# Second-half scheduling of the shared `misc` PSUM bank: router operand, query operand, logits and maxima reordered across PE, DVE and ACT

A Trainium2 kernel in raw Bass, reviewed for correctness before it was run.

## The reference

~~~python
import numpy as np
import jax
import jax.numpy as jnp
def _softmax(x, axis=-1):
    return jax.nn.softmax(x, axis=axis)
def _gelu(x):
    return jax.nn.gelu(x, approximate=True)
def _silu(x):
    return jax.nn.silu(x)
def _sigmoid(x):
    return jax.nn.sigmoid(x)
def _layernorm(x, axis=-1, eps=1e-05):
    m = jnp.mean(x, axis=axis, keepdims=True)
    v = jnp.var(x, axis=axis, keepdims=True)
    return (x - m) / jnp.sqrt(v + eps)
def _scatter_add(tgt, idx, src, axis=0):
    return tgt.at[idx].add(src)
def _segment_sum(src, seg, n):
    return jax.ops.segment_sum(src, seg, n)
kernel_name = 'mk_seq_preln_d1_jaxref_r8_f59ed2'
def setup_inputs(seed: int=0):
    np.random.seed(seed)
    _w = jnp.asarray
    def _L0_attn_setup():
        import jax, jax.numpy as jnp
        import numpy as np
        NUM_HEADS = 16
        def _stablemax3_s(x):
            pos = 1.0 + x * (1.0 + 0.5 * x * (1.0 + x / 3.0))
            neg = 1.0 / (1.0 - x * (1.0 - 0.5 * x * (1.0 - x / 3.0)))
            return jnp.where(x >= 0, pos, neg)
        def stablemax3(logits, axis=-1):
            logits = logits - jnp.max(logits, axis=axis, keepdims=True)
            s = _stablemax3_s(logits)
            return s / jnp.sum(s, axis=axis, keepdims=True)
        key = jax.random.key(seed)
        k1, k2, k3 = jax.random.split(key, 3)
        B, S, D = (2, 256, 128)
        x = jax.random.normal(k1, (B, S, D), dtype=jnp.float32)
        w_qkv = jax.random.normal(k2, (3 * D, D), dtype=jnp.float32) * 0.02
        w_out = jax.random.normal(k3, (D, D), dtype=jnp.float32) * 0.02
        b_out = jnp.zeros((D,), dtype=jnp.float32)
        return {'x': x, 'w_qkv': w_qkv, 'w_out': w_out, 'b_out': b_out}
    _L0_attn_in = _L0_attn_setup()
    def _L0_ffn_setup():
        import jax, jax.numpy as jnp
        import numpy as np
        B, S, D, F, E, K = (4, 256, 128, 512, 4, 2)
        key = jax.random.key(seed)
        k = jax.random.split(key, 6)
        x = jax.random.normal(k[0], (B, S, D), jnp.float32)
        router_w = jax.random.normal(k[1], (D, E), jnp.float32) * D ** (-0.5)
        router_b = jnp.zeros((E,), jnp.float32)
        w1 = jax.random.normal(k[2], (E, D, F), jnp.float32) * 0.02
        w3 = jax.random.normal(k[3], (E, D, F), jnp.float32) * 0.02
        w2 = jax.random.normal(k[4], (E, F, D), jnp.float32) * 0.02
        return {'x': x, 'router_w': router_w, 'router_b': router_b, 'w1': w1, 'w3': w3, 'w2': w2}
    _L0_ffn_in = _L0_ffn_setup()
    _d = {'L0_attn_x': _L0_attn_in['x'], 'L0_attn_w_qkv': _L0_attn_in['w_qkv'], 'L0_attn_w_out': _L0_attn_in['w_out'], 'L0_attn_b_out': _L0_attn_in['b_out'], 'L0_ffn_router_w': _L0_ffn_in['router_w'], 'L0_ffn_router_b': _L0_ffn_in['router_b'], 'L0_ffn_w1': _L0_ffn_in['w1'], 'L0_ffn_w3': _L0_ffn_in['w3'], 'L0_ffn_w2': _L0_ffn_in['w2']}
    _x0 = _d['L0_attn_x']
    _d['L0_attn_x'] = jax.random.normal(jax.random.fold_in(jax.random.key(seed), 1), (32, 256, 128), dtype=_x0.dtype)
    del _x0
    return _d
def reference(L0_attn_x, L0_attn_w_qkv, L0_attn_w_out, L0_attn_b_out, L0_ffn_router_w, L0_ffn_router_b, L0_ffn_w1, L0_ffn_w3, L0_ffn_w2):
    def _L0_attn_ref(x, w_qkv, w_out, b_out):
        import jax, jax.numpy as jnp
        import numpy as np
        NUM_HEADS = 16
        def _stablemax3_s(x):
            pos = 1.0 + x * (1.0 + 0.5 * x * (1.0 + x / 3.0))
            neg = 1.0 / (1.0 - x * (1.0 - 0.5 * x * (1.0 - x / 3.0)))
            return jnp.where(x >= 0, pos, neg)
        def stablemax3(logits, axis=-1):
            logits = logits - jnp.max(logits, axis=axis, keepdims=True)
            s = _stablemax3_s(logits)
            return s / jnp.sum(s, axis=axis, keepdims=True)
        B, S, D = x.shape
        H = NUM_HEADS
        hd = D // H
        scale = hd ** (-0.5)
        qkv = x @ w_qkv.T
        qkv = qkv.reshape(B, S, 3, H, hd)
        qkv = jnp.transpose(qkv, (2, 0, 3, 1, 4))
        q, k, v = (qkv[0], qkv[1], qkv[2])
        attn = jnp.einsum('bhsd,bhtd->bhst', q, k) * scale
        attn = stablemax3(attn, axis=-1)
        out = jnp.einsum('bhst,bhtd->bhsd', attn, v)
        out = jnp.transpose(out, (0, 2, 1, 3)).reshape(B, S, D)
        return out @ w_out.T + b_out
    def _L0_ffn_ref(x, router_w, router_b, w1, w3, w2):
        import jax, jax.numpy as jnp
        import numpy as np
        B, S, D, F, E, K = (4, 256, 128, 512, 4, 2)
        b, s, d = x.shape
        T = b * s
        e = router_w.shape[1]
        xf = x.reshape(T, d)
        logits = xf @ router_w + router_b
        probs = jax.nn.softmax(logits, axis=-1)
        top_p, top_i = jax.lax.top_k(probs, K)
        top_p = top_p / jnp.sum(top_p, axis=-1, keepdims=True)
        gates = jnp.zeros((T, e), xf.dtype).at[jnp.arange(T)[:, None], top_i].add(top_p)
        h = jax.nn.silu(jnp.einsum('td,edf->etf', xf, w1)) * jnp.einsum('td,edf->etf', xf, w3)
        expert_out = jnp.einsum('etf,efd->etd', h, w2)
        out = jnp.einsum('te,etd->td', gates, expert_out)
        return out.reshape(b, s, d)
    x = L0_attn_x
    x = x + _L0_attn_ref(_layernorm(x, axis=-1), L0_attn_w_qkv, L0_attn_w_out, L0_attn_b_out)
    x = x + _L0_ffn_ref(_layernorm(x, axis=-1), L0_ffn_router_w, L0_ffn_router_b, L0_ffn_w1, L0_ffn_w3, L0_ffn_w2)
    return x
_drawn_inputs = setup_inputs
def setup_inputs(seed=0):
    import zlib
    import numpy as np
    out = dict(_drawn_inputs(seed))
    spreads = {'L0_attn_b_out': (0.0, 0.1), 'L0_ffn_router_b': (0.0, 0.8)}
    factors = {'L0_attn_w_qkv': 8.0,
     'L0_attn_w_out': 8.0,
     'L0_ffn_router_w': 8.0,
     'L0_ffn_w1': 6.373,
     'L0_ffn_w3': 6.343,
     'L0_ffn_w2': 6.352}
    for name, (base, spread) in spreads.items():
        noise = np.random.default_rng([zlib.crc32(name.encode()), seed]).standard_normal(out[name].shape)
        drawn = base * np.exp(spread * noise) if base else spread * noise
        out[name] = jnp.asarray(drawn.astype(out[name].dtype))
    for name, factor in factors.items():
        out[name] = (out[name] * factor).astype(out[name].dtype)
    return out
~~~

## The kernel before

This version passed the check below.

Parts that the change does not touch are left out, as marked.

~~~python
import concourse.bass as bass
from concourse import mybir
from contextlib import ExitStack
def attention_then_experts_kernel(nc: bass.Bass, x: bass.AP, w_qkv: bass.AP, w_out: bass.AP, b_out: bass.AP,
                                  router_w: bass.AP, router_b: bass.AP, w1: bass.AP, w3: bass.AP, w2: bass.AP,
                                  out: bass.AP):
    F32 = mybir.dt.float32
    F32R = mybir.dt.float32r
    ALU = mybir.AluOpType
    ACT = mybir.ActivationFunctionType
    AX = mybir.AxisListType
    B, S, D = x.shape
    E, _, F = w1.shape
    H = 16
    HD = D // H
    SCALE = float(HD) ** -0.5
    EPS = 1e-5
    C = S // 128
    G = H // 4
    FB = F // 128
    NB = E * FB
    U = G * C
    HALF = 64
    MROW = 124
    STEP = HALF // HD
    GP = H // 2
    UP = NB // 2
    scratch = nc.dram_tensor("qk_scratch", [4, 128, S], F32).ap()
    gate_scratch = nc.dram_tensor("gate_scratch", [128, C * E], F32).ap()
# ... lines 30 to 32 left out
    with ctx:
        def sb(name, shape, dt=F32):
            return ctx.enter_context(nc.sbuf_tensor(name, shape, dt))
        def sem(name):
            return ctx.enter_context(nc.semaphore(name))
# ... lines 38 to 100 left out
        sc = ctx.enter_context(nc.psum_tensor("sc", [128, 2, 4 * S], F32))
        up = ctx.enter_context(nc.psum_tensor("up", [128, 2, 2 * S], F32))
        up_b, up_a = up[:, 0, :], up[:, 1, :]
        pv = ctx.enter_context(nc.psum_tensor("pv", [128, 2, S], F32))
        misc = ctx.enter_context(nc.psum_tensor("misc", [128, 512], F32))
# ... lines 106 to 127 left out
        xnT_full = sem("xnT_full")
        xnT_ok = sem("xnT_ok")
        qk_full = sem("qk_full")
        qk_out = sem("qk_out")
        qk_hi_ok = sem("qk_hi_ok")
        qk_ok = sem("qk_ok")
        v_full = sem("v_full")
        v_ok = sem("v_ok")
        qk_stored = sem("qk_stored")
        stacked = [sem(f"stacked{i}") for i in range(2)]
        s_full = sem("s_full")
        s_used = sem("s_used")
        mT_full = sem("mT_full")
        mx_hi_ok = sem("mx_hi_ok")
        mx_ok = sem("mx_ok")
        m_ok = sem("m_ok")
        ones_in = [sem(f"ones_in{i}") for i in range(2)]
        m_stacked = [sem(f"m_stacked{i}") for i in range(2)]
# ... lines 146 to 159 left out
        xn2T_full = sem("xn2T_full")
        xn2_out = sem("xn2_out")
        xn2_hi_ok = sem("xn2_hi_ok")
        xn2_lo_ok = sem("xn2_lo_ok")
        lg_full = sem("lg_full")
        lg_ok = sem("lg_ok")
        shift_ok = sem("shift_ok")
        exp_ok = sem("exp_ok")
# ... lines 168 to 181 left out
        STACKED = 16 * 12
        RANK = 2 + E.bit_length() - 1
        GATE = 4
# ... lines 185 to 209 left out
        def _(sp):
# ... lines 211 to 230 left out
            def batch_at(t, offset):
                return bass.AP(t.tensor, offset, [[D, 128], [128 * D, C], [1, D]])
            def first_half(i, off):
                n = no(i, off)
# ... lines 235 to 239 left out
                if has(i, off + 2):
                    after(sp, xn_ok, xn_used)
                    sp.dma_start(x_in[:], batch_at(x, x_from)).then_inc(x_loaded, 16)
                if isinstance(i, int) and n == -2:
                    other_weights()
                if has(i, off - 2):
# ... lines 246 to 249 left out
                if has(i, off + 1):
# ... lines 251 to 256 left out
                    sp.wait_ge(qk_stored, stored_qk)
                    if isinstance(i, int) and 0 <= n + 1 < 2:
                        sp.wait_ge(blank[par], 2)
                    for r, part in enumerate((0, 0, 2, 2)):
                        if isinstance(i, int) and n == -1:
                            continue
                        sp.dma_start(q_stack[par][r::STEP, :, :].bitcast(F32),
                                     scratch[part].rearrange("(g e) t -> e g t", g=GP)).then_inc(stacked[par], 16)
                    for r, part in enumerate((1, 3, 1, 3)):
                        of_head = scratch[part].rearrange("(g j d) t -> j d g t", g=GP, j=2)
                        for j in range(2):
                            sp.dma_start(k_pad[par][HALF * j + r:HALF * (j + 1):STEP, :, j, :].bitcast(F32),
                                         of_head[j]).then_inc(stacked[par], 16)
                    if isinstance(i, int) and 0 <= n + 1 < 2:
                        for j in range(2):
                            sp.dma_start(k_pad[par][MROW + 2 * j:MROW + 2 * j + 2, :, j, :].bitcast(F32),
# ... lines 273 to 276 left out
            def second_half(i, off):
# ... lines 278 to 281 left out
                if has(i, off + 1):
                    par = (off + 1) % 2
                    sp.wait_ge(m_ok, m_split_at)
                    sp.dma_start(q_stack[par][MROW:, :, :].bitcast(F32), m_split[:]).then_inc(m_stacked[par], 16)
                if has(i, off - 2):
# ... lines 287 to 298 left out
        def _(pool):
            nc.gpsimd.memset(ident[:], 0.0).then_inc(consts_ok, 1)
            nc.gpsimd.memset(earlier[:], 1.0).then_inc(consts_ok, 1)
            nc.gpsimd.memset(eps_all[:], EPS)
# ... lines 303 to 306 left out
            pool.wait_ge(consts_ok, 3)
            nc.gpsimd.affine_select(out=ident[:], in_=ident[:], compare_op=ALU.not_equal, fill=1.0, base=0,
                                    pattern=[[-1, 128]], channel_multiplier=1).then_inc(ident_ok, 1)
            nc.gpsimd.affine_select(out=earlier[:], in_=earlier[:], compare_op=ALU.is_ge, fill=0.0, base=-1,
# ... lines 311 to 319 left out
            def first_half(i, off):
                if has(i, off + 1):
# ... lines 322 to 327 left out
                    nc.gpsimd.tensor_tensor(qk_split[:, 1, :], qk[:], qk_split[:, 0, :].bitcast(F32),
                                            ALU.subtract).then_inc(qk_ok, 1)
                if isinstance(i, int) and no(i, off) == -1:
                    blank_stacks(pool, 1)
                if has(i, off - 2):
# ... lines 333 to 336 left out
            def second_half(i, off):
                lo, hi = (0 if has(i, off - 1) else C), (2 * C if has(i, off + 2) else C)
                if lo < hi:
                    n = no(i, off)
# ... lines 341 to 349 left out
                if lo < hi:
# ... lines 351 to 360 left out
                    if has(i, off + 2):
                        after(pool, xnT_full, n + 2)
                    nc.gpsimd.tensor_tensor(rstd[:, s], rstd0[:, s], newton[:, s], ALU.mult).then_inc(rstd_ok, 1)
                    nc.gpsimd.drain()
                    for t in range(lo, hi):
                        dst, src = ((xn2[:, t, :], y_acc[(off - 1) % 2][:, t, :]) if t < C
                                    else (xn[:, t - C, :], x_in[:, t - C, :]))
                        ins = nc.gpsimd.tensor_scalar(dst, src, mean_var[:, t, 0:1], rstd[:, t:t + 1], ALU.subtract,
                                                      ALU.mult)
                        if t == C - 1:
                            ins.then_inc(xn2_ok, 1)
                        if t == 2 * C - 1:
                            ins.then_inc(xn_ok, 1)
                if has(i, off - 1):
                    m = no(i, off) - 1
                    pool.wait_ge(xn2_out, m + 1)
                    after(pool, b_full, UP * m)
                    nc.gpsimd.tensor_tensor(xn2_hi[:], xn2_T[:], zero[:].to_broadcast([128, S]),
# ... lines 379 to 392 left out
                    while j:
                        pool.wait_ge(rank_step, RANK * m + step)
                        dst = above[:, :, :, 0:j] if j > 1 else rank[:].unsqueeze(3)
                        nc.gpsimd.tensor_tensor(dst, above[:, :, :, 0:j], above[:, :, :, j:2 * j],
                                                ALU.add).then_inc(rank_step, 1)
                        j, step = j // 2, step + 1
                if isinstance(i, int) and no(i, off) == 0:
                    pool.wait_ge(ld_bias, 16 * 3)
                if has(i, off):
# ... lines 402 to 409 left out
        def _(act):
            def first_half(i, off):
                n = no(i, off)
                act.preload_act_table_set("silu_and_others")
                def square(u):
# ... lines 415 to 417 left out
                    act.wait_ge(w_full, k + 1)
                    after(act, poly_ok, k - 1 if u > 1 else k - u)
                    nc.scalar.activation(w_sq[:, u % 2, :], sc[:, u % 2, :], ACT.Square).then_inc(sq_ok, 1)
                def silu(u):
# ... lines 422 to 424 left out
                    act.wait_ge(a_full, k + 1)
                    after(act, hid_ok, k - 1 if u > 1 else k - u)
                    nc.scalar.activation(silu_a[:, u % 2, :], up_a[:], ACT.Silu).then_inc(silu_ok, 1)
                silu(0)
                if isinstance(i, int) and n == -1:
                    act.wait_ge(qk_stored, 16)
                    act.wait_ge(blank[0], 2)
# ... lines 432 to 448 left out
                if has(i, off - 1):
                    m = n - 1
                    act.wait_ge(attnT_full, m + 1)
                    after(act, res_full, m)
                    nc.scalar.copy(attn_T[:], misc[:, 0:S]).then_inc(attnT_ok, 1)
                silu(5)
                square(6)
# ... lines 456 to 458 left out
            def second_half(i, off):
                n = no(i, off)
                act.preload_act_table_set("natural_log_exp_and_others")
                def log_of(g):
                    act.wait_ge(poly_ok, U * n + C * (g + 1))
                    nc.scalar.activation(poly[:, C * g:C * (g + 1), :], poly[:, C * g:C * (g + 1), :], ACT.Ln,
                                         bias=two[:]).then_inc(ln_ok, 1)
                def weights_of(g):
                    act.wait_ge(ln_ok, G * n + g + 1)
                    nc.scalar.activation(poly[:, C * g:C * (g + 1), :], poly[:, C * g:C * (g + 1), :], ACT.Exp,
                                         scale=-1.0).then_inc(p_ok, 1)
                if has(i, off):
                    log_of(0)
                lo, hi = (0 if has(i, off - 1) else C), (2 * C if has(i, off + 2) else C)
                if lo < hi:
                    k = n + 2
                    s = slice(lo, hi)
                    act.wait_ge(var_ok, k + 1)
                    nc.scalar.activation(ln_var[:, s], var_eps[:, s], ACT.Ln).then_inc(lnv_ok, 1)
                    act.wait_ge(lnv_ok, k + 1)
                    after(act, rstd_ok, k)
                    nc.scalar.activation(rstd0[:, s], ln_var[:, s], ACT.Exp, scale=-0.5).then_inc(rstd0_ok, 1)
                for g in range(G):
                    if has(i, off) and g < G - 1:
                        log_of(g + 1)
                    if has(i, off):
                        weights_of(g)
                    if g == G - 1 and has(i, off - 1):
                        m = n - 1
                        act.wait_ge(shift_ok, m + 1)
                        after(act, gates_ok, GATE * m)
                        nc.scalar.activation(exp_l[:], shifted[:], ACT.Exp).then_inc(exp_ok, 1)
            act.wait_ge(consts_v, 4)
            over_batches(act, first_half, second_half)
        @block.vector
        def _(dve):
            nc.vector.memset(two[:], 2.0).then_inc(consts_v, 1)
            for par in range(2):
                nc.vector.memset(v_pad[par][:], 0.0)
            nc.vector.memset(gates[0][:], 0.0).then_inc(consts_v, 1)
            dve.wait_ge(consts_v, 2)
            for par in range(2):
                nc.vector.memset(v_pad[par][:, :, :, 16 + HD], 1.0).then_inc(consts_v, 1)
            dve.wait_ge(wT_full, 1)
            by_part = misc[:].rearrange("p (s d) -> p s d", s=4)
            for part, factor in ((0, 1.0), (1, -SCALE), (2, 1.0), (3, 1.0)):
                nc.vector.tensor_scalar(proj_T[:, part, :], by_part[:, part, :], factor, None,
                                        ALU.mult).then_inc(proj_ok, 1)
            def split_weights(k, hi, lo, raw):
                nc.vector.tensor_copy(hi, raw).then_inc(split_ok, 1)
                dve.wait_ge(split_ok, 2 * k + 1)
# ... lines 510 to 517 left out
            def first_half(i, off):
# ... lines 519 to 527 left out
                def polynomial(u):
# ... lines 529 to 532 left out
                    nc.vector.scalar_tensor_tensor(poly[:, u, :], w_sq[:, u % 2, :], 3.0, sc[:, u % 2, :],
                                                   ALU.add, ALU.mult).then_inc(poly_ok, 1)
                if isinstance(i, int) and n == -1:
                    dve.wait_ge(ld_bias, 16 * 3)
                if isinstance(i, int) and n == 0:
                    split_w3()
                def values_copied():
# ... lines 540 to 542 left out
                    nc.vector.tensor_copy(v_pad[par][:, :, :, 16:16 + HD],
                                          misc[:, 0:C * D].rearrange("p (c h d) -> p c h d", c=C, d=HD)).then_inc(v_ok, 1)
                def normalized():
                    m = n - 1
                    by_head = misc[:].rearrange("p (a j b e) -> p a j b e", a=C * G // 2, j=4, e=16)
                    dve.wait_ge(oq_full, m + 1)
                    nc.vector.reciprocal(den_r[:], misc[:].rearrange("p (h e) -> p h e", e=16)[:, :, HD]).then_inc(den_ok, 1)
                    dve.wait_ge(den_ok, m + 1)
                    after(dve, attnT_full, m)
# ... lines 552 to 558 left out
                def attention_added():
# ... lines 560 to 563 left out
                    for c in range(C):
                        nc.vector.tensor_tensor(y_acc[par][:, c, :], misc[:, c * D:(c + 1) * D],
                                                x_resb[:, c, :], ALU.add).then_inc(y_ok, 1)
                def input_statistics():
# ... lines 568 to 570 left out
                for u in range(U):
                    if u == 0 and has(i, off - 2):
                        hidden(0)
                    if u == 1 and has(i, off + 1):
                        values_copied()
                    if u == 3 and has(i, off + 2):
                        input_statistics()
                    if u == U - 1 and has(i, off - 1):
                        attention_added()
                    if has(i, off):
                        polynomial(u)
                    if u > 0 and has(i, off - 2):
                        hidden(u)
                    if u == 3 and has(i, off - 1):
                        normalized()
                if isinstance(i, int) and n == -1:
                    split_w1()
            def second_half(i, off):
                n = no(i, off)
                def router_T():
                    m = n - 1
                    dve.wait_ge(xn2T_full, m + 1)
                    after(dve, xn2_lo_ok, m)
                    after(dve, lg_full, m)
                    nc.vector.tensor_copy(xn2_T[:], misc[:, 0:S]).then_inc(xn2_out, 1)
                def statistics():
                    lo, hi = (0 if has(i, off - 1) else C), (2 * C if has(i, off + 2) else C)
                    k = n + 2
                    if lo < hi:
                        if has(i, off - 1):
                            dve.wait_ge(y_ok, C * n)
                        after(dve, xn_ok, min(n + 2, B) if isinstance(i, int) else n + 2)
                        after(dve, xn2_ok, n - 1)
                        for c in range(C if has(i, off - 1) else 0):
                            nc.vector.bn_stats(stats[:, c, :], y_acc[(off - 1) % 2][:, c, :])
                        nc.vector.drain()
                        for s in range(lo, hi):
                            last = nc.vector.bn_aggr(mean_var[:, s, :], stats[:, s, :])
                        last.then_inc(agg_ok, 1)
                def scores_max(u):
                    g, c = u // C, u % C
                    dve.wait_ge(s_full, U * (n + 1) + u + 1)
                    by_row = mx[:, c, :].rearrange("p (j a) -> p j a", j=2)
                    nc.vector.tensor_reduce(by_row[:, :, 2 * g:2 * g + 2],
                                            sc[:, u % 2, :].rearrange("p (j k t) -> p j k t", j=2, k=2), AX.X, ALU.min,
                                            negate=True).then_inc(s_used, 1)
                def queries_and_keys_copied():
                    m = n + 2
                    dve.wait_ge(qk_full, m + 1)
                    after(dve, qk_ok, m)
                    nc.vector.tensor_copy(qk[:], misc[:]).then_inc(qk_out, 1)
                def queries_T():
                    m = n + 2
                    dve.wait_ge(xnT_full, m + 1)
                    after(dve, v_full, m)
                    nc.vector.tensor_copy(xn_T[:], misc[:, 0:S]).then_inc(xnT_ok, 1)
                def experts_added():
                    m, par = n - 2, off % 2
                    dve.wait_ge(down_full, m + 1)
                    nc.vector.tensor_tensor(y_acc[par][:], up[:, :, 0:D], y_acc[par][:], ALU.add).then_inc(acc_ok, 1)
                def route_logits():
                    m = n - 1
                    dve.wait_ge(lg_full, m + 1)
                    after(dve, gates_ok, GATE * m)
                    for c in range(C):
                        last = nc.vector.tensor_tensor(logits[:, c, :], misc[:, c * E:(c + 1) * E], router_b_all[:],
                                                       ALU.add)
                    last.then_inc(lg_ok, 1)
                    dve.wait_ge(lg_ok, m + 1)
                    nc.vector.tensor_reduce(top_l[:], logits[:], AX.X, ALU.max).then_inc(top_ok, 1)
                    dve.wait_ge(top_ok, m + 1)
                    after(dve, exp_ok, m)
                    nc.vector.tensor_tensor(shifted[:], logits[:], top_l[:].unsqueeze(2).to_broadcast([128, C, E]),
                                            ALU.subtract).then_inc(shift_ok, 1)
                def split_maxima():
                    m = n + 1
                    rows = mx[:].rearrange("p c (j g) -> p c j g", j=2)
                    dve.wait_ge(s_used, U * (m + 1))
                    after(dve, mT_full, m)
                    nc.vector.tensor_scalar(mx_split[:, :, :, 0, :], rows, 1.0, None, ALU.add).then_inc(mx_hi_ok, 1)
                    dve.wait_ge(mx_hi_ok, m + 1)
                    nc.vector.scalar_tensor_tensor(mx_split[:, :, :, 1, :], rows, 1.0,
                                                   mx_split[:, :, :, 0, :].bitcast(F32), ALU.add,
                                                   ALU.subtract).then_inc(mx_ok, 1)
                def maxima_out():
                    m = n + 1
                    dve.wait_ge(mT_full, m + 1)
                    after(dve, m_stacked[off % 2], pair_count(i, off, 16))
                    nc.vector.tensor_copy(m_split[:], misc[0:2 * H, 0:S]).then_inc(m_ok, 1)
                def compare():
                    for c in range(C):
# ... lines 662 to 670 left out
                        dve.wait_ge(exp_ok, m + 1)
                        op = nc.vector.scalar_tensor_tensor(chosen[:], rank[:], 1.5, exp_l[:], ALU.is_lt, ALU.mult)
                    if k == 1:
                        dve.wait_ge(gates_ok, GATE * m + 1)
                        op = nc.vector.tensor_reduce(chosen_sum[:], chosen[:], AX.X, ALU.add)
                    if k == 2:
                        dve.wait_ge(gates_ok, GATE * m + 2)
                        op = nc.vector.reciprocal(chosen_r[:], chosen_sum[:])
                    if k == 3:
                        dve.wait_ge(gates_ok, GATE * m + 3)
                        after(dve, gates_out, 16 * (m - 1))
                        op = nc.vector.tensor_tensor(gates[par][:], chosen[:],
                                                     chosen_r[:].unsqueeze(2).to_broadcast([128, C, E]), ALU.mult)
                    op.then_inc(gates_ok, 1)
                statistics()
                for u in range(U):
                    if u == 6 and has(i, off - 1):
                        router_T()
                    if has(i, off + 1):
                        scores_max(u)
                if has(i, off + 1):
                    split_maxima()
                if has(i, off - 2):
                    experts_added()
                if has(i, off + 1):
                    maxima_out()
                if has(i, off - 1):
                    route_logits()
                    compare()
                if has(i, off + 2):
                    queries_T()
                    queries_and_keys_copied()
                if has(i, off - 1):
                    for k in range(GATE):
                        gate_step(k)
            dve.wait_ge(consts_ok, 4)
            dve.wait_ge(consts_v, 4)
            over_batches(dve, first_half, second_half)
        @block.tensor
        def _(pe):
            pe.wait_ge(ident_ok, 1)
            pe.wait_ge(ld_proj, 16 * 2)
            for s in range(4):
                last = nc.tensor.transpose(misc[:, s * D:(s + 1) * D], poly[:, 4, s * D:(s + 1) * D], ident[:])
            last.then_inc(wT_full, 1)
            pe.wait_ge(proj_ok, 4)
            def exact(dst, lhs, rhs):
                terms = ((0, 0), (0, 1), (1, 0))
                for k, (a, b) in enumerate(terms):
                    last = nc.tensor.matmul(dst, lhs[a], rhs[b], start=(k == 0), stop=(k == len(terms) - 1))
                return last
            def weighted_values(i, off, g):
                n, par = no(i, off), off % 2
                pe.wait_ge(p_ok, G * n + g + 1)
                if g == 0:
                    pe.wait_ge(v_ok, n + 1)
                    after(pe, o_ok, n)
                    if has(i, off - 2):
                        pe.wait_ge(hid_ok, UP * (n - 1))
                first = 16 - 16 * (g % 2)
                for c in range(C):
                    for j in range(4):
                        at = (2 * (j % 2) + j // 2) * S
                        last = nc.tensor.matmul(pv[32 * j:32 * j + 32, g // 2, :],
                                                v_pad[par][:, c, 4 * g + j, first:first + 32],
                                                poly[:, C * g + c, at:at + S], start=(g % 2 == 0 and c == 0),
                                                stop=(g % 2 == 1 and c == C - 1))
                last.then_inc(pv_full, 1)
            def up(u, dst, hi, lo, full):
# ... lines 740 to 752 left out
            def up_b_unit(i, off, u):
                m = no(i, off)
                if u < 3:
                    after(pe, hid_ok, UP * m + u)
                elif u == 3:
                    pe.wait_ge(o_ok, min(m + 2, B) if isinstance(i, int) else m + 2)
                else:
                    pe.wait_ge(hid_ok, UP * m + u - 1)
                if u == 0:
                    after(pe, acc_ok, m)
                up(u, b_bank[u], w3_hi, w3_lo, b_full)
            def distances(i, off, u):
                m, par = no(i, off), off % 2
                g, c = u // C, u % C
                if u < 2:
                    pe.wait_ge(s_used, U * (m + 1) - 1 + u)
                else:
                    pe.wait_ge(poly_ok, U * m + u - 1)
                if u == 0:
                    pe.wait_ge(m_stacked[par], pair_count(i, off, 16))
                    if isinstance(i, int) and 0 <= m < 2:
                        pe.wait_ge(ones_in[par], 32)
                for k in range(2):
                    for j in range(2):
                        at = (2 * j + k) * S
                        last = nc.tensor.matmul(sc[:, u % 2, at:at + S],
                                                k_pad[par][:, 2 * g + k, j, c * 128:(c + 1) * 128],
                                                q_stack[par][:, 2 * g + k, :], start=True, stop=True)
                last.then_inc(w_full, 1)
            def first_half(i, off):
# ... lines 783 to 792 left out
                if has(i, off + 1):
                    m = n + 1
                    pe.wait_ge(qk_out, m + 1)
                    for c in range(C):
                        last = nc.tensor.matmul(misc[:, c * D:(c + 1) * D], xn_T[:, c * 128:(c + 1) * 128],
                                                proj_T[:, 2, :], start=True, stop=True)
                    last.then_inc(v_full, 1)
                if has(i, off - 1):
# ... lines 801 to 804 left out
                if has(i, off - 1):
                    m = n - 1
                    pe.wait_ge(o_ok, m + 1)
                    if has(i, off + 1):
                        pe.wait_ge(v_ok, n + 2)
                    else:
                        pe.wait_ge(lg_ok, m)
                        if has(i, off):
                            pe.wait_ge(m_ok, n + 1)
                    for c in range(C):
                        for a in range(G // 2):
                            at = (c * G // 2 + a) * 128
                            last = nc.tensor.transpose(misc[:, at:at + 128], o_T[:, a, c * 128:(c + 1) * 128], ident[:])
                    last.then_inc(oq_full, 1)
                distance(3)
# ... lines 820 to 823 left out
                if has(i, off - 1):
                    m = n - 1
                    pe.wait_ge(attn_ok, m + 1)
                    for c in range(C):
                        last = nc.tensor.transpose(misc[:, c * 128:(c + 1) * 128], attn[:, c, :], ident[:])
                    last.then_inc(attnT_full, 1)
                ups(5)
                distance(6)
                if has(i, off - 1):
                    m = n - 1
                    pe.wait_ge(attnT_ok, m + 1)
                    for c in range(C):
                        last = nc.tensor.matmul(misc[:, c * D:(c + 1) * D], attn_T[:, c * 128:(c + 1) * 128],
                                                proj_T[:, 3, :], start=True, stop=True)
                    last.then_inc(res_full, 1)
                ups(6)
                distance(7)
                ups(7)
            def second_half(i, off):
                n = no(i, off)
                if isinstance(i, int) and n == 0:
                    pe.wait_ge(split_ok, 4)
                    pe.wait_ge(ld_experts, 16 * 3)
                    pe.wait_ge(ld_bias, 16 * 3)
                def scores(u):
                    m, par = n + 1, (off + 1) % 2
                    g, c = u // C, u % C
                    if u < 2:
                        after(pe, poly_ok, U * m - 1 + u)
                        if u == 0:
                            pe.wait_ge(stacked[par], pair_count(i, off + 1, STACKED))
                    else:
                        pe.wait_ge(s_used, U * m + u - 1)
                    for k in range(2):
                        for j in range(2):
                            at, rows = (2 * j + k) * S, slice(HALF * j, HALF * j + 60)
                            last = nc.tensor.matmul(sc[:, u % 2, at:at + S],
                                                    q_stack[par][rows, 2 * g + k, c * 128:(c + 1) * 128],
                                                    k_pad[par][rows, 2 * g + k, j, :], start=True, stop=True)
                    last.then_inc(s_full, 1)
                def down(e, c):
                    if not has(i, off - 2):
                        return
                    m = n - 2
                    if e == 0:
                        if c == 0:
                            pe.wait_ge(hid_ok, UP * (m + 1) - 1)
                        else:
                            pe.wait_ge(silu_ok, UP * (m + 1))
                    pe.wait_ge(gated, UP * m + FB // 2 * (e + 1))
                    for f in range(FB):
                        last = nc.tensor.matmul((up_b, up_a)[c][:, 0:D], hid[:, FB * e + f, c * 128:(c + 1) * 128],
                                                w2_sb[:, FB * e + f, :], start=(e == 0 and f == 0),
                                                stop=(e == E - 1 and f == FB - 1))
                    if e == E - 1 and c == C - 1:
                        last.then_inc(down_full, 1)
                def score(u):
                    if has(i, off + 1):
                        scores(u)
                def maxima_T():
                    pe.wait_ge(mx_ok, n + 2)
                    if has(i, off - 1):
                        pe.wait_ge(xn2_out, n)
                    else:
                        pe.wait_ge(v_ok, n + 2)
                    for c in range(C):
                        last = nc.tensor.transpose(misc[0:2 * H, c * 128:(c + 1) * 128],
                                                   mx_split[:, c].rearrange("p j h g -> p (j h g)").bitcast(F32), ident[:])
                    last.then_inc(mT_full, 1)
                def queries_operand():
                    m = n + 2
                    pe.wait_ge(xn_ok, m + 1)
                    if has(i, off - 1):
                        pe.wait_ge(lg_ok, n)
                    elif has(i, off + 1):
                        pe.wait_ge(m_ok, n + 2)
                    for c in range(C):
                        last = nc.tensor.transpose(misc[:, c * 128:(c + 1) * 128], xn[:, c, :], ident[:])
                    last.then_inc(xnT_full, 1)
                def queries_and_keys():
                    m = n + 2
                    pe.wait_ge(xnT_ok, m + 1)
                    nc.tensor.matmul(misc[:, 0:S], proj_T[:, 0, :], xn_T[:], start=True, stop=True)
                    nc.tensor.matmul(misc[:, S:2 * S], proj_T[:, 1, :], xn_T[:], start=True,
                                     stop=True).then_inc(qk_full, 1)
                def router_operand():
                    m = n - 1
                    pe.wait_ge(xn2_ok, m + 1)
                    pe.wait_ge(y_ok, C * (m + 1))
                    for c in range(C):
                        last = nc.tensor.transpose(misc[:, c * 128:(c + 1) * 128], xn2[:, c, :], ident[:])
                    last.then_inc(xn2T_full, 1)
                def router_logits():
                    m = n - 1
                    pe.wait_ge(xn2_out, m + 1)
                    if has(i, off + 1):
                        pe.wait_ge(m_ok, n + 2)
                    for c in range(C):
                        cs = slice(c * 128, (c + 1) * 128)
                        last = nc.tensor.matmul(misc[:, c * E:(c + 1) * E], xn2_T[:, cs], rw[:], start=True, stop=True)
                    last.then_inc(lg_full, 1)
                down(0, 0)
                score(0)
                score(1)
                down(0, 1)
                down(1, 0)
                score(2)
                score(3)
                down(1, 1)
                down(2, 0)
                score(4)
                score(5)
                down(2, 1)
                if has(i, off - 1):
                    router_operand()
                down(3, 0)
                score(6)
                score(7)
                down(3, 1)
                if has(i, off):
                    weighted_values(i, off, 0)
                    weighted_values(i, off, 1)
                if has(i, off + 1):
                    maxima_T()
                if has(i, off - 1):
                    up_a_unit(i, off - 1, 0)
                    router_logits()
                    up_b_unit(i, off - 1, 0)
                if has(i, off + 2):
                    queries_operand()
                if has(i, off):
                    weighted_values(i, off, 2)
                if has(i, off + 2):
                    queries_and_keys()
            over_batches(pe, first_half, second_half)
_INS = ['L0_attn_x', 'L0_attn_w_qkv', 'L0_attn_w_out', 'L0_attn_b_out', 'L0_ffn_router_w', 'L0_ffn_router_b',
        'L0_ffn_w1', 'L0_ffn_w3', 'L0_ffn_w2']
_OUTS = [((32, 256, 128), 'float32')]
def kernel(**inputs):
    import numpy as _np
    import concourse.bacc as _bacc
    from concourse import mybir as _mybir
    from concourse.bass_utils import run_bass_kernel_spmd as _run
    nc = _bacc.Bacc("TRN2", target_bir_lowering=False, num_devices=1)
    arrays, args = {}, []
    for name in _INS:
        a = _np.ascontiguousarray(inputs[name])
        arrays[f"in_{name}_dram"] = a
        args.append(nc.dram_tensor(f"in_{name}_dram", a.shape, _mybir.dt.from_np(a.dtype), kind="ExternalInput").ap())
    for i, (shape, dtype) in enumerate(_OUTS):
        dt = _mybir.dt.from_np(_np.dtype(dtype))
        args.append(nc.dram_tensor(f"out_{i}_dram", shape, dt, kind="ExternalOutput").ap())
# ... lines 976 to 980 left out
~~~

## The change

The change shortens the serial chain through the one-bank `misc` tile in the second half of each trip. The query operand is transposed straight after the router operand, into columns S to 2S, so both can be copied out in one visit by the vector engine. Router logits then run before the maxima transpose, with the bias add pulled into the score loop, and the query/key projection follows the maxima. On ScalarE the router's exponential moves ahead of the last weight group, so that routing finishes sooner.

~~~diff
--- before.py
+++ after.py
@@ -480,15 +480,15 @@
                     nc.scalar.activation(rstd0[:, s], ln_var[:, s], ACT.Exp, scale=-0.5).then_inc(rstd0_ok, 1)
                 for g in range(G):
                     if has(i, off) and g < G - 1:
                         log_of(g + 1)
-                    if has(i, off):
-                        weights_of(g)
                     if g == G - 1 and has(i, off - 1):
                         m = n - 1
                         act.wait_ge(shift_ok, m + 1)
                         after(act, gates_ok, GATE * m)
                         nc.scalar.activation(exp_l[:], shifted[:], ACT.Exp).then_inc(exp_ok, 1)
+                    if has(i, off):
+                        weights_of(g)
             act.wait_ge(consts_v, 4)
             over_batches(act, first_half, second_half)
         @block.vector
         def _(dve):
@@ -589,8 +589,10 @@
                 n = no(i, off)
                 def router_T():
                     m = n - 1
                     dve.wait_ge(xn2T_full, m + 1)
+                    if has(i, off + 2):
+                        dve.wait_ge(xnT_full, n + 3)
                     after(dve, xn2_lo_ok, m)
                     after(dve, lg_full, m)
                     nc.vector.tensor_copy(xn2_T[:], misc[:, 0:S]).then_inc(xn2_out, 1)
                 def statistics():
@@ -622,21 +624,23 @@
                 def queries_T():
                     m = n + 2
                     dve.wait_ge(xnT_full, m + 1)
                     after(dve, v_full, m)
-                    nc.vector.tensor_copy(xn_T[:], misc[:, 0:S]).then_inc(xnT_ok, 1)
+                    nc.vector.tensor_copy(xn_T[:], misc[:, S:2 * S]).then_inc(xnT_ok, 1)
                 def experts_added():
                     m, par = n - 2, off % 2
                     dve.wait_ge(down_full, m + 1)
                     nc.vector.tensor_tensor(y_acc[par][:], up[:, :, 0:D], y_acc[par][:], ALU.add).then_inc(acc_ok, 1)
-                def route_logits():
+                def biased_logits():
                     m = n - 1
                     dve.wait_ge(lg_full, m + 1)
                     after(dve, gates_ok, GATE * m)
                     for c in range(C):
                         last = nc.vector.tensor_tensor(logits[:, c, :], misc[:, c * E:(c + 1) * E], router_b_all[:],
                                                        ALU.add)
                     last.then_inc(lg_ok, 1)
+                def shifted_logits():
+                    m = n - 1
                     dve.wait_ge(lg_ok, m + 1)
                     nc.vector.tensor_reduce(top_l[:], logits[:], AX.X, ALU.max).then_inc(top_ok, 1)
                     dve.wait_ge(top_ok, m + 1)
                     after(dve, exp_ok, m)
@@ -685,21 +689,25 @@
                 statistics()
                 for u in range(U):
                     if u == 6 and has(i, off - 1):
                         router_T()
+                    if u == 6 and has(i, off + 2):
+                        queries_T()
+                    if u == 7 and has(i, off - 1):
+                        biased_logits()
                     if has(i, off + 1):
                         scores_max(u)
                 if has(i, off + 1):
                     split_maxima()
                 if has(i, off - 2):
                     experts_added()
+                if has(i, off - 1):
+                    shifted_logits()
                 if has(i, off + 1):
                     maxima_out()
                 if has(i, off - 1):
-                    route_logits()
                     compare()
                 if has(i, off + 2):
-                    queries_T()
                     queries_and_keys_copied()
                 if has(i, off - 1):
                     for k in range(GATE):
                         gate_step(k)
@@ -879,50 +887,49 @@
                         last.then_inc(down_full, 1)
                 def score(u):
                     if has(i, off + 1):
                         scores(u)
-                def maxima_T():
-                    pe.wait_ge(mx_ok, n + 2)
-                    if has(i, off - 1):
-                        pe.wait_ge(xn2_out, n)
-                    else:
-                        pe.wait_ge(v_ok, n + 2)
-                    for c in range(C):
-                        last = nc.tensor.transpose(misc[0:2 * H, c * 128:(c + 1) * 128],
-                                                   mx_split[:, c].rearrange("p j h g -> p (j h g)").bitcast(F32), ident[:])
-                    last.then_inc(mT_full, 1)
-                def queries_operand():
-                    m = n + 2
-                    pe.wait_ge(xn_ok, m + 1)
-                    if has(i, off - 1):
-                        pe.wait_ge(lg_ok, n)
-                    elif has(i, off + 1):
-                        pe.wait_ge(m_ok, n + 2)
-                    for c in range(C):
-                        last = nc.tensor.transpose(misc[:, c * 128:(c + 1) * 128], xn[:, c, :], ident[:])
-                    last.then_inc(xnT_full, 1)
-                def queries_and_keys():
-                    m = n + 2
-                    pe.wait_ge(xnT_ok, m + 1)
-                    nc.tensor.matmul(misc[:, 0:S], proj_T[:, 0, :], xn_T[:], start=True, stop=True)
-                    nc.tensor.matmul(misc[:, S:2 * S], proj_T[:, 1, :], xn_T[:], start=True,
-                                     stop=True).then_inc(qk_full, 1)
                 def router_operand():
                     m = n - 1
                     pe.wait_ge(xn2_ok, m + 1)
                     pe.wait_ge(y_ok, C * (m + 1))
                     for c in range(C):
                         last = nc.tensor.transpose(misc[:, c * 128:(c + 1) * 128], xn2[:, c, :], ident[:])
                     last.then_inc(xn2T_full, 1)
+                def queries_operand():
+                    m = n + 2
+                    pe.wait_ge(xn_ok, m + 1)
+                    after(pe, v_ok, m)
+                    for c in range(C):
+                        last = nc.tensor.transpose(misc[:, S + c * 128:S + (c + 1) * 128], xn[:, c, :], ident[:])
+                    last.then_inc(xnT_full, 1)
                 def router_logits():
                     m = n - 1
                     pe.wait_ge(xn2_out, m + 1)
-                    if has(i, off + 1):
-                        pe.wait_ge(m_ok, n + 2)
+                    if has(i, off + 2):
+                        pe.wait_ge(xnT_ok, n + 3)
                     for c in range(C):
                         cs = slice(c * 128, (c + 1) * 128)
                         last = nc.tensor.matmul(misc[:, c * E:(c + 1) * E], xn2_T[:, cs], rw[:], start=True, stop=True)
                     last.then_inc(lg_full, 1)
+                def maxima_T():
+                    pe.wait_ge(mx_ok, n + 2)
+                    if has(i, off - 1):
+                        pe.wait_ge(lg_ok, n)
+                    elif has(i, off + 2):
+                        pe.wait_ge(xnT_ok, n + 3)
+                    for c in range(C):
+                        last = nc.tensor.transpose(misc[0:2 * H, c * 128:(c + 1) * 128],
+                                                   mx_split[:, c].rearrange("p j h g -> p (j h g)").bitcast(F32), ident[:])
+                    last.then_inc(mT_full, 1)
+                def queries_and_keys():
+                    m = n + 2
+                    pe.wait_ge(xnT_ok, m + 1)
+                    if has(i, off + 1):
+                        pe.wait_ge(m_ok, n + 2)
+                    nc.tensor.matmul(misc[:, 0:S], proj_T[:, 0, :], xn_T[:], start=True, stop=True)
+                    nc.tensor.matmul(misc[:, S:2 * S], proj_T[:, 1, :], xn_T[:], start=True,
+                                     stop=True).then_inc(qk_full, 1)
                 down(0, 0)
                 score(0)
                 score(1)
                 down(0, 1)
@@ -935,27 +942,29 @@
                 score(5)
                 down(2, 1)
                 if has(i, off - 1):
                     router_operand()
+                if has(i, off + 2):
+                    queries_operand()
                 down(3, 0)
                 score(6)
                 score(7)
+                if has(i, off - 1):
+                    router_logits()
                 down(3, 1)
                 if has(i, off):
                     weighted_values(i, off, 0)
                     weighted_values(i, off, 1)
                 if has(i, off + 1):
                     maxima_T()
                 if has(i, off - 1):
                     up_a_unit(i, off - 1, 0)
-                    router_logits()
+                if has(i, off + 2):
+                    queries_and_keys()
+                if has(i, off - 1):
                     up_b_unit(i, off - 1, 0)
-                if has(i, off + 2):
-                    queries_operand()
                 if has(i, off):
                     weighted_values(i, off, 2)
-                if has(i, off + 2):
-                    queries_and_keys()
             over_batches(pe, first_half, second_half)
 _INS = ['L0_attn_x', 'L0_attn_w_qkv', 'L0_attn_w_out', 'L0_attn_b_out', 'L0_ffn_router_w', 'L0_ffn_router_b',
         'L0_ffn_w1', 'L0_ffn_w3', 'L0_ffn_w2']
 _OUTS = [((32, 256, 128), 'float32')]
~~~

## The check

The check is the build for the chip, then a run in the instruction-level simulator with its race detector on. The run must end, and the outputs must be finite and agree with the reference within bounds. The ways it can end:

A. it passes
B. a data race: two accesses to the same memory (SBUF, PSUM or DRAM) that nothing orders, a PSUM bank conflict among them
C. a semaphore race: a wait that different increments can meet, or an increment or clear that is not ordered with a wait and can change what the wait sees
D. deadlock or hang: instructions wait on each other for ever, whether the build finds the cycle, the simulator stops, or the run times out
E. NaN or inf turns up in an output or on the way
F. wrong values: finite, but they differ from the reference by more than the check allows
G. a read of memory that was never written or still holds another tile's data, or an access out of bounds
H. the build refuses the kernel: no space, an operand or instruction that the hardware rules do not allow, or a check of the builder such as low-precision accumulation
I. the chip stops the program with an error

## The review, before the run

The place of most risk is `misc`, a single PSUM bank. Any PE write to it that overlaps a DVE or ACT read is a conflict, even at other columns. The new PE order is `router_operand`, `queries_operand`, `router_logits`, `maxima_T`, `queries_and_keys`. The DVE order is `router_T`, `queries_T`, `biased_logits`, `maxima_out`, `queries_and_keys_copied`.

**`misc`, steady trips (n from 1 to 29)**
- `router_operand` waits `y_ok, C * (m + 1)`, behind `attention_added`, the last first-half reader.
- `queries_operand` follows at once into S:2S. `router_T` must not read 0:S during it, and `dve.wait_ge(xnT_full, n + 3)` holds it back. Batch n+2 brings `xnT_full` to n+3.
- `router_logits` waits `xn2_out` n and `xnT_ok` n+3, so both copies are finished.
- `maxima_T` waits `lg_ok` n, which is batch n-1's bias add.
- `queries_and_keys` waits `m_ok` n+2, which is batch n+1's maxima copy.
- The next first half starts its values matmul on `qk_out`, still the last DVE read.

**`misc`, prologue**
- n=-2: only the query path runs. Set-up reads are closed by `pe.wait_ge(proj_ok, 4)`, and `queries_and_keys` waits `xnT_ok` 1.
- n=-1 and 0: no router work. `after(pe, v_ok, m)` asks for 1 and 2, exactly the values copied in that trip's first half. `maxima_T` takes the `elif` and waits `xnT_ok` n+3.

**`misc`, tail**
- n=30: no query operand; `router_T` and `router_logits` drop the query waits under the same `has(i, off + 2)`.
- Trip 31's first half waits `lg_ok` 30 and `m_ok` 32, both reached in trip 30.
- Trip 32 waits `lg_ok` 31, reached in trip 31.

**Deadlock: PE against DVE**
- `score(7)` needs `s_used` at U*m+6, i.e. `scores_max(0..5)`, which precede `router_T`.
- `biased_logits` at u=7 waits for `router_logits`, which PE issues after `score(7)` and which does not need `scores_max(6)` or `(7)`.
- `experts_added` needs `down(3, 1)`, which sits after `router_logits` and before `maxima_T`.
- `queries_operand` needs `xn_ok`. Pool produces it from the statistics at the start of DVE's half and from ACT's `Ln`/`Exp`, placed after `log_of(0)`. None of these waits on DVE's u=6 work.

**Deadlock: ACT**
- `exp_l` now stands before `weights_of(3)`. PE's second half needs only groups 0 to 2, and `weights_of(2)` is issued before `exp_l`.
- `shift_ok` needs `down(3, 1)`, which is ahead of every `weighted_values` call in that half. Group 3 is not consumed in the second half. No cycle.

**SBUF reuse**
- `xn_T` is overwritten earlier, but `after(dve, v_full, m)` requires n+2, so batch n+1's values matmul has read it. Its query/key matmul is older still on PE.
- `xn` keeps Pool's `after(pool, xnT_full, n + 2)`.
- `logits` keeps `after(dve, gates_ok, GATE * m)` before its write, and `shifted_logits` waits `lg_ok` before reading.
- `exp_l` keeps its `gates_ok` and `shift_ok` waits.

**PSUM bits and layout**
The transposes write disjoint columns. The PSUM page of the Trainium skill says that a `first_mm` write clears bits and leaves data in place. Nothing accumulates across instructions in `misc`, so the second transpose cannot damage the first. S + 256 columns is 512, exactly the bank. Write and read slices agree at `S:2 * S`.

**Counts and numerics**
No semaphore gains or loses an increment. The arithmetic is unchanged. In the loop form the waits use offsets such as n+3 that already occurred as `m + 1`.

**Least trusted**
The `misc` hand-over around `maxima_T` and `queries_and_keys` deserves the least trust, because its old waits were replaced. The omitted first-half PE lines and `up_a_unit` cannot be read. The relative order of the up, down and weighted-value work is the same as before, so their old waits should still hold.

Chances: A 90, B 4, C 1, D 3, E 0.3, F 0.8, G 0.3, H 0.5, I 0.1.

Forecast: A

## The result

The version passed the check.

## An earlier try

An earlier version of this change failed with a data race:

~~~text
PsumBankConflict: PSUM bank conflict (core 0): DVE READ(misc) and the earlier PE WRITE(misc) both use PSUM bank 7, partitions 0-31, and nothing orders them: the earlier instruction is PE instruction #222 and engine DVE is only synchronized with PE instructions through #220. Two engines may not access one 2048-byte PSUM bank within the same 32-partition quadrant at the same time, reads included and whether or not their bytes overlap (here partitions 0-127 on PE and 0-127 on DVE): the bank is one single-ported RAM per partition and the hardware does not arbitrate. On trn2 the NEFF runs to completion and NRT reports TRAINIUM_NC_ERROR_TYPE_PSUM_COLLISION (NRT_EXEC_COMPLETED_WITH_ERR, code 1004), a colliding read can return corrupted data and a colliding Activation or DVE write is mostly dropped; measured for every pairing of a PE write, an Activation read or write and a DVE read or write in one block, clean across quadrants and across banks. Order the two with a semaphore wait, or put them on different banks. (neuron-cc's scheduler fences such pairs, in a pass concourse does not run; Tile serializes the accesses to each PSUM bank.)
[cut]
~~~

From that version to this one:

~~~diff
--- before.py
+++ after.py
@@ -584,18 +584,20 @@
                     if u == 3 and has(i, off - 1):
                         normalized()
                 if isinstance(i, int) and n == -1:
                     split_w1()
             def second_half(i, off):
                 n = no(i, off)
                 def router_T():
                     m = n - 1
                     dve.wait_ge(xn2T_full, m + 1)
+                    if has(i, off + 2):
+                        dve.wait_ge(xnT_full, n + 3)
                     after(dve, xn2_lo_ok, m)
                     after(dve, lg_full, m)
                     nc.vector.tensor_copy(xn2_T[:], misc[:, 0:S]).then_inc(xn2_out, 1)
                 def statistics():
                     lo, hi = (0 if has(i, off - 1) else C), (2 * C if has(i, off + 2) else C)
                     k = n + 2
                     if lo < hi:
                         if has(i, off - 1):
                             dve.wait_ge(y_ok, C * n)
@@ -890,20 +892,19 @@
                     m = n - 1
                     pe.wait_ge(xn2_ok, m + 1)
                     pe.wait_ge(y_ok, C * (m + 1))
                     for c in range(C):
                         last = nc.tensor.transpose(misc[:, c * 128:(c + 1) * 128], xn2[:, c, :], ident[:])
                     last.then_inc(xn2T_full, 1)
                 def queries_operand():
                     m = n + 2
                     pe.wait_ge(xn_ok, m + 1)
-                    if m > 0 if isinstance(i, int) else True:
-                        pe.wait_ge(v_ok, m)
+                    after(pe, v_ok, m)
                     for c in range(C):
                         last = nc.tensor.transpose(misc[:, S + c * 128:S + (c + 1) * 128], xn[:, c, :], ident[:])
                     last.then_inc(xnT_full, 1)
                 def router_logits():
                     m = n - 1
                     pe.wait_ge(xn2_out, m + 1)
                     if has(i, off + 2):
                         pe.wait_ge(xnT_ok, n + 3)
                     for c in range(C):
~~~

## Why

**The decided place: `router_T` against `queries_operand`.** `misc` is one 2 KiB bank (`[128, 512]` in F32), so different columns give no protection. PE now issues `router_operand` into columns 0:S and then `queries_operand` into S:2S, with no wait for `router_T` in between (its `v_ok` wait is for a DVE copy of the first half). `xn2T_full` is incremented on the last router transpose, so it says nothing about the query transposes.

In the earlier try that was the only wait in `router_T` on a PE write of the same trip. It stopped with "DVE READ(misc) and the earlier PE WRITE(misc) both use PSUM bank 7". Of DVE's reads of `misc` in this half, `router_T` was the one with no wait reaching the query transposes. The passing version adds `dve.wait_ge(xnT_full, n + 3)` under `has(i, off + 2)`, the same condition that issues `queries_operand`. Batch n+2's transposes raise `xnT_full` to n+3.

**The added wait closes no cycle.** In PE's code `queries_operand` comes before `score(6)`, and in DVE's code `router_T` comes before `scores_max(6)`. `queries_operand` needs `xn_ok`, which Pool gives after `statistics()` at the head of DVE's half, and `v_ok` from the first half.

**The mirror hand-over.** `router_logits` writes `misc` while `queries_T` could still be reading it. `pe.wait_ge(xnT_ok, n + 3)` orders the two; `xn2_out` alone would cover only the first of DVE's two copies. Without that line the same kind of conflict should appear (not run).

**Later hand-overs.** `maxima_T` waits `lg_ok` n, the bias add of batch n-1, or `xnT_ok` n+3 where no router work runs. `queries_and_keys` waits `m_ok` n+2, the maxima copy of batch n+1. The next values matmul waits `qk_out`. In trips 31 and 32 the first half waits `lg_ok` 30 with `m_ok` 32, then `lg_ok` 31. Each value is reached one trip earlier.

**The moved bias add.** In PE's code `score(7)` precedes `router_logits`. `score(7)` waits for `s_used` at U*m+6, which is `scores_max(0)` to `scores_max(5)`. In DVE's code all six precede `biased_logits`, which stands at u=7. Placed before `scores_max(5)`, `biased_logits` would wait on `lg_full` behind a `score(7)` that waits on DVE: a deadlock (not run).

**ACT.** `exp_l` now precedes `weights_of(3)` but follows `weights_of(2)`. PE's second half consumes only groups 0 to 2. `shift_ok` needs `down(3, 1)`, which PE issues before `weighted_values(i, off, 0)`, so ACT's wait ends.

**SBUF and columns.** `queries_T` overwrites `xn_T` earlier than before, yet `after(dve, v_full, m)` holds it until batch n+1's values matmul has read it. Write and read agree on S to 2S. A copy left at `misc[:, 0:S]` would have put the wrong data into `xn_T`, and so into queries, keys and values (not run).

**Not settled.** Two places differ between the tries. The rewrite to `after(pe, v_ok, m)` looks equivalent, but the body of `after` is left out and no run separates the two. The report's instruction numbers are not tied to a trip here. `up_a_unit` is left out. No time is shown, so any gain in speed is open.

## On a chip

Nothing shown ran on a chip, so neither the speed nor the result there is known. The PSUM page of the Trainium skill says the hardware does not arbitrate one bank and quadrant between engines; the order here rests on increments attached to the producing PE and DVE instructions, which that page says fire on completion.

## The review in hindsight

The forecast was right, and the deciding step was "`router_T` must not read 0:S during it, and `dve.wait_ge(xnT_full, n + 3)` holds it back". That is the exact hand-over at which the earlier try failed. The review reached it by treating `misc` as one bank from the start, "even at other columns", and by working out that batch n+2 brings `xnT_full` to n+3.

It also checked that the new wait cannot hang, by following `xn_ok` back to the statistics at the start of DVE's half, and it counted the `s_used` values that let `biased_logits` sit at u=7.

One real flaw is the choice of the least trusted place. It named the hand-over "around `maxima_T` and `queries_and_keys`" because old waits were replaced there. The thinner place was the one where PE now writes twice in a row with no DVE visit between, since there a wait had to be added to a reader that was otherwise untouched. The earlier run broke there.

## What to carry to other kernels

When a second PE write is batched behind a first into the same quadrants of one PSUM bank, every reader of the first must wait for the last write of the batch, even if the columns are disjoint. The next writer must likewise wait for every reader of the batch, not the first alone. Put such an added wait under the same condition as the write it covers, then follow that write's own inputs back to make sure none stands behind the new wait.
